# A change to a kernel

A Trainium2 kernel in raw Bass. Each change is traced through the code before it is run; then its result is given, and at the end why.

## The inputs

From the reference program:

~~~python
kernel_name = 'mk_early_fusion_embed_d1_tok_img768_r4_d04811'
~~~

The reference program's inputs, by name, type and shape:

~~~text
x: float32 [32, 3, 224, 224]
x_txt: int32 [32, 128]
itok_BS_0_4095: int32 [32, 128]
L0_tok_ln1_g: float32 [768]
L0_tok_ln1_b: float32 [768]
L0_tok_W_proj: float32 [768, 192]
L0_tok_b_proj: float32 [192]
L0_tok_ln2_g: float32 [192]
L0_tok_ln2_b: float32 [192]
L0_tok_pos_embedding: float32 [1, 197, 192]
L0_tok_cls_token: float32 [1, 1, 192]
L0_txt_token_has_int: float32 [50257]
L0_txt_token_signed_norm: float32 [50257]
L0_txt_token_log_norm: float32 [50257]
L0_txt_token_is_zero: float32 [50257]
L0_txt_token_is_one: float32 [50257]
L0_txt_token_is_pow2: float32 [50257]
L0_txt_var_family_onehot: float32 [1024, 64]
L0_txt_var_family_id: int32 [1024]
L0_txt_var_outer_norm: float32 [1024]
L0_txt_var_inner_norm: float32 [1024]
L0_txt_var_has_outer: float32 [1024]
L0_txt_var_has_inner: float32 [1024]
L0_txt_var_group_id: int32 [1024]
L0_txt_ln_g: float32 [85]
L0_txt_ln_b: float32 [85]
L0_txt_W1: float32 [85, 64]
L0_txt_b1: float32 [64]
L0_txt_W2: float32 [64, 192]
L0_txt_b2: float32 [192]
L0_txt_scale: float32 []
L0_attn_gamma: float32 [192]
L0_attn_W_in: float32 [384, 192]
L0_attn_b_in: float32 [384]
L0_attn_conv_w: float32 [384, 4]
L0_attn_A: float32 [384, 16]
L0_attn_Bp: float32 [384, 16]
L0_attn_C: float32 [384, 16]
L0_attn_W_out: float32 [192, 384]
L0_attn_b_out: float32 [192]
L0_ffn_Ws: float32 [192, 8]
L0_ffn_bs: float32 [8]
L0_ffn_W1: float32 [8, 192, 768]
L0_ffn_b1: float32 [8, 768]
L0_ffn_W2: float32 [8, 768, 192]
L0_ffn_b2: float32 [8, 192]
~~~

## The kernel

This version passes the check below. Parts that the changes do not touch are left out, as marked.

~~~python
from contextlib import ExitStack
import concourse.bass as bass
from concourse import mybir
F32 = mybir.dt.float32
I32 = mybir.dt.int32
ALU = mybir.AluOpType
ACT = mybir.ActivationFunctionType
AX = mybir.AxisListType
B = 32
D = 192
HD = D // 2
IMG, PATCH, CH = 224, 16, 3
GRID = IMG // PATCH
# ... lines 14 to 16 left out
NCHUNK, Q = 4, 82
LP = NCHUNK * Q
CB = B * NCHUNK
# ... lines 20 to 22 left out
HALO = TAPS - 1
W = Q + HALO
EB = 96
NBLK = E // EB
KO = E // 128
GE = 8
# ... lines 29 to 31 left out
NEX, FF = 8, 768
FC = FF // 128
V = 50257
NVAR = 1024
NF = 64
# ... lines 37 to 40 left out
XROWS = NEX * CAP + SPARE * 128
# ... lines 42 to 46 left out
KT = 128
KR = D - KT
# ... lines 49 to 54 left out
def bank(nc, ctx, name, shape):
    t = ctx.enter_context(nc.psum_tensor(name, [128, 512], F32))
    n = 1
    for s in shape[1:]:
        n *= s
    v = t[0:shape[0], 0:n]
    if len(shape) == 3:
        v = v.rearrange("p (a b) -> p a b", a=shape[1])
    return v
def embed_images(nc, io, dr, keep):
    with ExitStack() as ctx:
        def sb(name, shape, dt=F32):
            return ctx.enter_context(nc.sbuf_tensor(name, shape, dt))
        def sem(name):
            return ctx.enter_context(nc.semaphore(name))
        R = GP_ROWS
# ... lines 71 to 80 left out
        b2 = sb("b2", [R, D])
# ... lines 82 to 111 left out
        turned = sem("turned")
# ... lines 113 to 121 left out
        tick = keep["tick"]
# ... lines 123 to 169 left out
        def _(pool):
            pool.memset(keep["ident"][:], 0.0).then_inc(const, 1)
# ... lines 172 to 194 left out
        def _(act):
            for k in range(KC):
                c, p0 = k // 2, (k % 2) * 128
                act.dma_start(wp[:, k, :], wv[c, p0:p0 + 128, :]).then_inc(w_in, 16)
            for tile, name in ((bias1, "L0_tok_b_proj"), (g2, "L0_tok_ln2_g"), (b2, "L0_tok_ln2_b")):
                act.dma_start(tile[:], io[name].partition_broadcast(R)).then_inc(w_in, 16)
            with nc.allow_non_contiguous_dma(reason="per-feature vectors of a few values"):
                for k in range(KC):
                    c, p0 = k // 2, (k % 2) * 128
                    act.dma_start(g1[:, k:k + 1], gv[c, p0:p0 + 128].unsqueeze(1)).then_inc(w_in, 16)
                    act.dma_start(b1[:, k:k + 1], bv[c, p0:p0 + 128].unsqueeze(1)).then_inc(w_in, 16)
# ... lines 206 to 220 left out
            def normalise(g, w, j):
                act.activation(xc[j][:], xg[g % 2][:, :, bass.ds(w * PATCH, PATCH)], ACT.Identity,
                               bias=nb[g % 2][:, bass.ds(w, 1)], scale=rs[g % 2][:, bass.ds(w, 1)]
                               ).then_inc(x_normed, 1)
            def take(i, j):
                act.wait_ge(turned, i + 1)
                act.wait_ge(projected, i + 1)
                act.copy(xt[j][:, 0:3, :], ps_t[j][0][:])
                act.copy(xt[j][:, 3:6, :], ps_t[j][1][:]).then_inc(turned_out, 1)
            act.sem_inc(projected, 2)
# ... lines 231 to 265 left out
        def _(pe):
            def turn(i, j):
# ... lines 268 to 273 left out
                t.then_inc(turned, 1)
# ... lines 275 to 280 left out
            pe.sem_inc(turned_out, 2)
            pe.sem_inc(y_taken, 2)
# ... lines 283 to 297 left out
        def _(dve):
# ... lines 299 to 393 left out
            dve.sem_inc(w_ready, 1)
            dve.wait_ge(bias_mm, 1)
            link(dve.tensor_tensor(bias1[:], bias1[:], ps_b[:], ALU.add))
            for g in range(NGRP):
# ... lines 398 to 403 left out
                for n in range(2):
# ... lines 405 to 411 left out
                    if not g:
                        dve.wait_ge(pos_in, 16 * (GB + 2))
                        part = pos[:, n * GRID // 2:(n + 1) * GRID // 2, :]
# ... lines 415 to 417 left out
                if not g:
                    link(dve.tensor_tensor(cls_row[:, 0:D], cls[:, 0, :], cls[:, 1, :], ALU.add))
                    link(dve.bn_stats(cls_row[:, D:HR], cls_row[:, 0:D]))
                    dve.sem_inc(cls_ok, 1)
# ... lines 422 to 434 left out
def embed_text(nc, io, dr, keep):
    with ExitStack() as ctx:
        def sb(name, shape, dt=F32):
            return ctx.enter_context(nc.sbuf_tensor(name, shape, dt))
        def sem(name):
            return ctx.enter_context(nc.semaphore(name))
# ... lines 441 to 444 left out
        HB = B // NU
# ... lines 446 to 468 left out
        ht = [sb(f"htt{j}", [NF + 1, 4, 128]) for j in range(2)]
        ot = [sb(f"ott{j}", [128, 4, HR]) for j in range(4)]
        w1 = sb("w1t", [FEAT, NF])
        w2 = sb("w2t", [NF + 1, D])
# ... lines 473 to 479 left out
        pp = [bank(nc, ctx, f"pp{j}", [128, 512]) for j in range(2)]
        pt = [bank(nc, ctx, f"pt{j}", [FEAT, 4, 128]) for j in range(2)]
        po = [bank(nc, ctx, f"po{j}", [128, 2, 256]) for j in range(2)]
        ph = [bank(nc, ctx, f"ph{j}", [128, 512]) for j in range(2)]
# ... lines 484 to 495 left out
        turned = sem("t_turned")
        xt_ready = sem("t_xt")
        hid = sem("t_hid")
# ... lines 499 to 511 left out
        def _(sp):
            tables.load(sp)
            sp.dma_start(w1[:], io[T + "W1"]).then_inc(w_in, 16)
            sp.dma_start(w2[0:NF, :], io[T + "W2"]).then_inc(w_in, 16)
            sp.dma_start(w2[NF:NF + 1, :], io[T + "b2"].unsqueeze(0)).then_inc(w_in, 16)
# ... lines 517 to 536 left out
        def _(pool):
# ... lines 538 to 542 left out
            for j in range(2):
                pool.memset(ht[j][NF:NF + 1, :, :], 1.0).then_inc(iot, 1)
# ... lines 545 to 548 left out
        def _(dve):
# ... lines 550 to 564 left out
            def inputs(u):
                s = slice(u * HB, (u + 1) * HB)
                def bc(ap):
                    return ap.unsqueeze(2).to_broadcast([128, HB, NF])
                cols = io64[:, :].unsqueeze(1).to_broadcast([128, HB, NF])
                tt(sel[:, s, 0, :], vri[:, s, 68:69].to_broadcast([128, HB, NF]), cols, ALU.is_equal)
                link(tt(sel[:, s, 1, :], bc(ff[:, s, 1]), cols, ALU.is_equal))
                tt(mo[:, s, 0:NF], vr[:, s, 0:NF], bc(va[:, s]), ALU.mult)
                link(tt(sel[:, s, 1, :], sel[:, s, 1, :], bc(va2[:, s]), ALU.mult))
                tt(mo[:, s, NF:2 * NF], vr[:, s, 0:NF], bc(tlv[:, s]), ALU.mult)
                tt(mo[:, s, 2 * NF:3 * NF], sel[:, s, 1, :], bc(va[:, s]), ALU.mult)
                tt(mo[:, s, 3 * NF:4 * NF], sel[:, s, 1, :], bc(tlv[:, s]), ALU.mult)
# ... lines 577 to 587 left out
            def features(u):
                s = slice(u * HB, (u + 1) * HB)
# ... lines 590 to 618 left out
            def scales(u):
                s = slice(u * HB, (u + 1) * HB)
# ... lines 621 to 637 left out
            ts(w2[:, :], w2[:, :], sc[:, 0:1], None, ALU.mult).then_inc(w2_ready, 1)
# ... lines 639 to 647 left out
        def _(act):
            for u in range(NU):
                s = slice(u * HB, (u + 1) * HB)
                act.activation(ft[:, s, 5:5 + NF + 4], vr[:, s, 0:NF + 4], ACT.Copy).then_inc(ft_copied, 1)
            tables.functions(act)
            act.wait_ge(p_in, 80)
            for k in range(2):
                act.wait_ge(p_turned, k + 1)
                act.activation(wi[0:HD, k, :], ph[k][0:HD, 0:E], ACT.Identity, scale=gam[:, k:k + 1]).then_inc(p_taken, 1)
            for k, n in enumerate((2, KO - 2)):
                act.wait_ge(p_turned, 2 + k + 1)
                act.activation(wo[:, 2 * k:2 * k + n, :].rearrange("p a d -> p (a d)"), ph[k][:, 0:n * D], ACT.Copy
# ... lines 660 to 664 left out
            def normalise(n):
                for b in range(4 * n, 4 * n + 4):
                    a = act.activation(ft[:, b, :], ft[:, b, :], ACT.Identity, scale=ve[:, b:b + 1], bias=nz[:, b:b + 1])
# ... lines 668 to 672 left out
            for m in range(NG4 + 2):
                if m < NG4:
                    act.wait_ge(turned, m + 1)
                    if m >= 2:
                        act.wait_ge(hid, m - 1)
                    act.activation(xt[m % 2][:, :, :], pt[m % 2][:], ACT.Identity, bias=lb[:, 0:1], scale=lg[:, 0:1]
                                   ).then_inc(xt_ready, 1)
                if 1 <= m <= NG4:
                    n = m - 1
                    act.wait_ge(hid, n + 1)
                    if n >= 2:
                        act.wait_ge(outp, 2 * (n - 1))
                    act.activation(ht[n % 2][0:NF, :, :].rearrange("p a b -> p (a b)"), ph[n % 2][0:NF, :], ACT.Gelu,
                                   bias=bb[:, 0:1]).then_inc(ht_ready, 1)
# ... lines 687 to 690 left out
                if m >= 2:
# ... lines 692 to 694 left out
                    for k in range(2):
                        act.wait_ge(outp, 2 * n + k + 1)
                        act.activation(ot[n % 4][:, 2 * k:2 * k + 2, 0:D], po[k][:, :, 0:D], ACT.Copy).then_inc(taken, 1)
        @block.tensor
        def _(pe):
            ident = keep["ident"]
# ... lines 701 to 708 left out
            def turn(n):
# ... lines 710 to 712 left out
                for k in range(4):
                    t = pe.transpose(pt[n % 2][:, k, :], ft[:, 4 * n + k, :], ident[:])
                t.then_inc(turned, 1)
# ... lines 716 to 718 left out
            for k in range(2):
                for m in range(3):
                    t = pe.transpose(ph[k][0:HD, m * 128:(m + 1) * 128], win_row[:, m, k * HD:(k + 1) * HD], ident[:])
                t.then_inc(p_turned, 1)
            for k in range(2):
                pe.wait_ge(p_taken, k + 1)
                for n in range(2 * (2, KO - 2)[k]):
                    t = pe.transpose(ph[k][:, n * HD:(n + 1) * HD],
                                     wout_row[:, n % 2, (2 * k + n // 2) * 128:(2 * k + n // 2 + 1) * 128],
                                     ident[0:HD, 0:HD])
                t.then_inc(p_turned, 1)
            pe.wait_ge(w_in, 16 * 7)
            for m in range(NG4 + 2):
# ... lines 732 to 739 left out
                if 1 <= m <= NG4:
# ... lines 741 to 746 left out
                    pe.matmul(ph[n % 2][0:NF, :], w1[:], xt[n % 2][:, :, :].rearrange("p a b -> p (a b)"), start=True,
                              stop=True).then_inc(hid, 1)
                if m >= 2:
# ... lines 750 to 752 left out
                    for k in range(2):
                        if n:
                            pe.wait_ge(taken, 2 * (n - 1) + k + 1)
                        for q in range(2):
                            a = pe.matmul(po[k][:, q, 0:D], ht[n % 2][:, 2 * k + q, :], w2[:], start=True, stop=True)
                        a.then_inc(outp, 1)
class MixerTables:
    def __init__(self, nc, io, dr, keep, sb, sem):
        self.nc, self.io, self.dr, self.keep = nc, io, dr, keep
        self.abc = sb("abc", [EB, 3, NBLK, NS])
        self.cw = sb("cw", [EB, NBLK, TAPS])
        self.lam = sb("lam", [EB, NBLK, NS])
        self.c2 = sb("c2", [EB, NBLK, NS])
        self.t1 = sb("t1", [EB, NBLK, NS])
        self.lags = sb("lags", [EB, 3, NBLK, NS])
        self.u3 = sb("u3", [EB, NBLK])
        self.ex = sb("ex", [EB, NBLK, NS, Q])
        self.mex = sb("mex", [EB, Q])
        self.kr = sb("kr", [EB, NBLK, KREV])
# ... lines 772 to 779 left out
    def load(self, sp):
        io = self.io
        for n, name in enumerate(["A", "Bp", "C"]):
            sp.dma_start(self.abc[:, n, :, :], io["L0_attn_" + name].rearrange("(k p) n -> p k n", p=EB)
                         ).then_inc(self.arrived, 16)
        sp.dma_start(self.cw[:, :, :], io["L0_attn_conv_w"].rearrange("(k p) n -> p k n", p=EB)).then_inc(self.arrived, 16)
    def store(self, sp):
        dr, keep, out = self.dr, self.keep, self.out
        sp.wait_ge(self.done_k, 1)
        sp.dma_start(dr["kd"].rearrange("(k p) n -> p k n", p=EB), self.kr[:]).then_inc(out, 16)
        sp.dma_start(dr["lamd"].rearrange("(k p n) -> p k n", p=EB, n=NS), self.lam[:]).then_inc(out, 16)
        sp.dma_start(dr["c2d"].rearrange("(k p n) -> p k n", p=EB, n=NS), self.c2[:]).then_inc(out, 16)
# ... lines 792 to 796 left out
    def constants(self, pool):
        keep, iot, mex = self.keep, self.consts, self.mex
# ... lines 799 to 813 left out
        pool.affine_select(out=own[:], in_=own[:], compare_op=ALU.is_ge, fill=0.0, base=0,
                           pattern=[[-NS, GE]], channel_multiplier=1).then_inc(iot, 1)
        pool.wait_ge(iot, 8)
        pool.affine_select(out=own[:], in_=own[:], compare_op=ALU.is_ge, fill=0.0, base=NS - 1,
                           pattern=[[NS, GE]], channel_multiplier=-1).then_inc(iot, 1)
        pool.wait_ge(iot, 9)
    def functions(self, act):
        abc, ex = self.abc, self.ex
# ... lines 822 to 826 left out
        act.activation(ex[:], ex[:], ACT.Exp).then_inc(self.powers, 1)
    def work(self, pool):
        abc, cw, lags, t1, c2, kr, ex, u3 = (self.abc, self.cw, self.lags, self.t1, self.c2, self.kr, self.ex, self.u3)
# ... lines 830 to 836 left out
        def tap(j):
            return cw[:, :, j:j + 1].to_broadcast([EB, NBLK, NS])
# ... lines 839 to 841 left out
        tt(ex[:].rearrange("p k n q -> p (k n) q"),
           self.lam[:].rearrange("p k n -> p (k n)").unsqueeze(2).to_broadcast([EB, NBLK * NS, Q]),
           self.mex[:, :].unsqueeze(1).to_broadcast([EB, NBLK * NS, Q]), ALU.mult).then_inc(self.argument, 1)
# ... lines 845 to 864 left out
        link(tt(ex[:].rearrange("p k n q -> p (k n) q"), ex[:].rearrange("p k n q -> p (k n) q"),
                c2[:].rearrange("p k n -> p (k n)").unsqueeze(2).to_broadcast([EB, NBLK * NS, Q]), ALU.mult))
        n = NS // 2
        while n > 1:
            link(tt(ex[:, :, 0:n, :], ex[:, :, 0:n, :], ex[:, :, n:2 * n, :], ALU.add))
            n //= 2
        link(tt(kr[:, :, 0:Q], ex[:, :, 0, :], ex[:, :, 1, :], ALU.add))
        pool.sem_inc(self.done_k, 1)
def hold(eng, tick):
    eng.sem_inc(tick, 1)
def normalise_in(nc, io, dr, keep, xn):
    with ExitStack() as ctx:
        def sb(name, shape, dt=F32):
            return ctx.enter_context(nc.sbuf_tensor(name, shape, dt))
        def sem(name):
            return ctx.enter_context(nc.semaphore(name))
# ... lines 881 to 890 left out
        pz = [[bank(nc, ctx, f"pz{j}{k}", [HD, 4, CB]) for k in range(2)] for j in range(2)]
# ... lines 892 to 896 left out
        ready = [sem("z_ready0"), sem("z_ready1")]
        turned = [sem("z_turned0"), sem("z_turned1")]
        taken = [sem("z_taken0"), sem("z_taken1")]
        ones = sem("ones4")
        tick = keep["tick"]
# ... lines 902 to 910 left out
        def turned_token(j, k, i):
            return pz[j][k][:, 2 * i:2 * i + 2, :].rearrange("p k (b c) -> p k b c", c=NCHUNK).unsqueeze(4)
# ... lines 913 to 927 left out
        def _(dve):
# ... lines 929 to 958 left out
            def take(m, k):
                dve.wait_ge(turned[1], 2 * m + k + 1)
                hold(dve, tick_d)
# ... lines 962 to 964 left out
            def make(m, k):
# ... lines 966 to 968 left out
                c.then_inc(ready[1], 1)
# ... lines 970 to 976 left out
            for n, (lo, hi) in enumerate(PARTS4):
# ... lines 978 to 991 left out
        def _(act):
            def take(m, k):
                act.wait_ge(turned[0], 2 * m + k + 1)
                hold(act, tick)
                for i in range(2):
                    c = act.activation(scatter_cols(TS * m + 4 * k + i), turned_token(0, k, i), ACT.Copy)
                c.then_inc(taken[0], 1)
            def make(m, k):
                for i in range(2):
                    t = TS * m + 4 * k + i
                    c = act.activation(z[0][k][:, i, :], token(t), ACT.Identity, scale=zs[:, bass.ds(t, 1)],
                                       bias=nz[:, bass.ds(t, 1)])
                c.then_inc(ready[0], 1)
            for n, (lo, hi) in enumerate(PARTS4):
# ... lines 1006 to 1022 left out
        def _(pe):
            def turn(m, j, k):
                pe.wait_ge(ready[j], 2 * m + k + 1)
                pe.wait_ge(taken[j], 2 * m + k + 1)
                for i in range(2):
                    for f in range(2):
                        t = pe.transpose(pz[j][k][:, 2 * i + f, :], z[j][k][:, i, f * HD:(f + 1) * HD], keep["ident"][:])
                t.then_inc(turned[j], 1)
            for j in range(2):
                pe.sem_inc(taken[j], 2)
# ... lines 1033 to 1038 left out
IU = EB // 4
TU = [4] * 10 + [3] * 14
UNITS = XU + IU + len(TU)
XHEAD = 8
NYT = 4
def unit_order(last):
    order = [("I", n) for n in range(IU)]
    if last:
        return order + [("T", n) for n in range(len(TU))]
    order += [("X", n) for n in range(XHEAD)]
    for n in range(len(TU)):
        order += [("T", n), ("X", XHEAD + n)]
    assert len(order) == UNITS and XHEAD + len(TU) == XU
    return order
def mix(nc, io, dr, keep, xn):
    with ExitStack() as ctx:
        def sb(name, shape, dt=F32):
# ... lines 1056 to 1063 stand in the diff
        ht = [sb(f"hs{j}", [128, B, NCHUNK]) for j in range(2)]
        rr = [sb(f"rr{j}", [128, Q]) for j in range(2)]
        bd = [sb(f"bd{j}", [128, GE, Q]) for j in range(2)]
        mc = sb("mc5", [128, NBLK * NG, GE])
        aq = sb("aq5", [128, NBLK * NG])
        yt = [sb(f"yt{j}", [EB, 4, CB]) for j in range(NYT)]
        pa = [bank(nc, ctx, f"pa{j}", [128, 4, 128]) for j in range(4)]
        pst = bank(nc, ctx, "pst", [128, B, NCHUNK])
        pb = [bank(nc, ctx, f"pb{j}", [128, 4, Q]) for j in range(2)]
        setup = sem("set5")
        aq_ok = sem("aq_ok")
# ... lines 1075 to 1077 left out
        free = [sem("free_act"), sem("free_dve")]
# ... lines 1079 to 1084 left out
        added = sem("added")
        step = sem("s5")
        stored = [sem(f"yst{j}") for j in range(NYT)]
        tick = keep["tick"]
# ... lines 1089 to 1095 left out
        def cols(j, e):
            return gp[j][0:W, e * GPW:e * GPW + 128]
        @block.sync
        def _(sp):
            def load(k, g, done=None):
                j = g % 3
                if done is not None:
                    sp.wait_ge(unit, done)
                    hold(sp, tick_s)
                first = k * EB + g * GE
                src = bass.AP(tensor=dr["kd"].tensor, offset=first * KREV, ap=[[1, 96], [KREV, GE], [1, Q]])
                sp.dma_start(gp[j][:, 0:GE * GPW].rearrange("r (e q) -> r e q", q=GPW)[:, :, 0:Q], src
                             ).then_inc(g_in[j], 16)
                lamsrc = bass.AP(tensor=dr["lamd"].tensor, offset=first * NS, ap=[[0, 96], [1, GE * NS]])
                sp.dma_start(lg[j][:], lamsrc).then_inc(g_in[j], 16)
            def body(k, last):
# ... lines 1112 to 1116 left out
                for m, (kind, n) in enumerate(unit_order(last)):
                    if kind == "T":
                        t0 = sum(TU[:n])
                        sp.wait_ge(free[m % 2], start(k) // 2 + m // 2 + 3)
                        hold(sp, tick_s)
                        sp.dma_start(dr["yd"][bass.ds(k * EB, EB), t0 * CB:(t0 + TU[n]) * CB],
                                     yt[n % NYT][:, 0:TU[n], :].rearrange("e t c -> e (t c)")
# ... lines 1124 to 1129 left out
            for j in range(NYT):
                sp.wait_ge(stored[j], 16 * (NBLK * len(TU) // NYT + 1))
        @block.gpsimd
        def _(pool):
            for j in range(3):
                pool.memset(gp[j][:, GE * GPW:], 0.0).then_inc(setup, 1)
            for j in range(2):
                pool.memset(ht[j][:, :, 0], 0.0).then_inc(setup, 1)
            pool.tensor_tensor(mc[:], own[:, :].unsqueeze(1).to_broadcast([128, NBLK * NG, GE]),
                               c2c[:, :].unsqueeze(2).to_broadcast([128, NBLK * NG, GE]), ALU.mult).then_inc(setup, 1)
            pool.wait_ge(setup, 6)
            pool.sem_inc(inter, 4)
            with pool.Fori(0, NBLK) as k:
                for g in range(NG):
                    n = k * NG + g
                    pool.wait_ge(r_ok, n + 1)
                    hold(pool, tick_p)
                    pool.wait_ge(inter, 2 * n + 2)
                    hold(pool, tick_p)
                    pool.tensor_tensor(bd[g % 2][:], rr[g % 2][:, :].unsqueeze(1).to_broadcast([128, GE, Q]),
                                       mc[:, bass.ds(n, 1), :].rearrange("p a e -> p (a e)").unsqueeze(2)
                                       .to_broadcast([128, GE, Q]), ALU.mult).then_inc(bd_ok, 1)
        def read_unit(eng, copy, k, first, m, kind, n):
            who = m % 2
            eng.wait_ge(unit, first + m + 1)
# ... lines 1155 to 1168 stand in the diff
                hold(eng, tick if who == 0 else tick_d)
                copy(yt[q][:, 0:TU[n], :], p[0:EB, 0:TU[n], :]).then_inc(free[who], 1)
        @block.scalar
        def _(act):
            def copy(out, in_):
                return act.activation(out, in_, ACT.Copy)
            def tables(k, g):
                n = k * NG + g
                j = g % 2
                v = g % 3
                act.wait_ge(g_in[v], 32 * (k * (NG // 3) + g // 3 + 1))
                hold(act, tick)
                act.activation(gp[v][:, 0:GE * GPW].rearrange("r (e q) -> r e q", q=GPW)[:, :, Q:GPW],
                               lg[v][:, :].rearrange("r (e n) -> r e n", n=NS), ACT.Exp,
                               scale=sexp[:, 0:1], bias=sexp[:, 1:2]).then_inc(p_ok, 1)
                act.wait_ge(bd_ok, n + 1)
                hold(act, tick)
                act.activation(rr[j][:], texp[:, :], ACT.Exp, scale=lamc[:, bass.ds(n, 1)]).then_inc(r_ok, 1)
            act.activation(aq[:], lamc[:], ACT.Exp, scale=float(Q)).then_inc(aq_ok, 1)
            act.sem_inc(bd_ok, 2)
            act.sem_inc(st_ok, 2)
            for j in range(NYT):
                act.sem_inc(stored[j], 16)
            for m in range(0, XU, 2):
                read_unit(act, copy, 0, 0, m, "X", m)
                if m in (8, 16):
                    tables(0, m // 8 - 1)
            def body(k, last):
                for m, (kind, n) in enumerate(unit_order(last)):
                    if m % 2 == 0:
                        read_unit(act, copy, k, start(k), m, kind, n)
# ... lines 1200 to 1207 left out
        def _(dve):
            def carry(k, g):
# ... lines 1210 to 1213 left out
                hold(dve, tick)
                dve.tensor_copy(ht[j][:, :, 1], pst[:, :, 0]).then_inc(step, 1)
                for c in range(2, NCHUNK):
                    dve.wait_ge(step, 3 * n + c - 1)
                    ins = dve.scalar_tensor_tensor(out=ht[j][:, :, c], in0=ht[j][:, :, c - 1],
                                                   scalar=aq[:, bass.ds(n, 1)], in1=pst[:, :, c - 1],
                                                   op0=ALU.mult, op1=ALU.add)
                    ins.then_inc(step, 1)
                dve.wait_ge(step, 3 * n + 3)
                hold(dve, h_ok)
            def add(k, g):
                n = k * NG + g
                for q in range(2):
                    dve.wait_ge(inter, 2 * n + q + 5)
# ... lines 1228 to 1234 stand in the diff
                read_unit(dve, dve.tensor_copy, 0, 0, m, "X", m)
            def body(k, last):
                for m, (kind, n) in enumerate(unit_order(last)):
                    if m % 2 == 0:
                        continue
                    if m == IU + (1 if last else 5):
                        add(k, NG - 2)
                        add(k, NG - 1)
                    read_unit(dve, dve.tensor_copy, k, start(k), m, kind, n)
                    if kind == "I":
# ... lines 1245 to 1255 left out
        def _(pe):
            ident = keep["ident"]
            def bank(before, m):
                pe.wait_ge(free[m % 2], before // 2 + m // 2 + 1)
                return pa[m % 4]
            def input_unit(k, before, m, n):
                p = bank(before, m)[0:W, :, :].rearrange("w a b -> w (a b)")
                for i in range(4):
                    b, c = divmod(4 * n + i, NCHUNK)
                    for f in range(2):
                        rows = HD + f
                        mm = pe.matmul(p[:, i * EB:(i + 1) * EB], xn[0:rows, f, b, c * Q:c * Q + W],
                                       keep["wi"][0:rows, f, bass.ds(k * EB, EB)],
                                       start=(f == 0), stop=(f == 1))
                mm.then_inc(unit, 1)
            def turn_states(k, g):
                n = k * NG + g
                for who in range(2):
                    pe.wait_ge(s_ok[who], n + 1)
                pe.wait_ge(h_ok, n + 1)
                pe.transpose(pst[:, :, :].rearrange("s b c -> s (b c)"), sm[g % 2][:], ident[:]).then_inc(st_ok, 1)
            def reach(k, g):
# ... lines 1278 to 1280 left out
                for q in range(2):
                    pe.wait_ge(added, 2 * n + q + 1)
                    pe.matmul(pb[q][:].rearrange("c e t -> c (e t)"), ht[g % 2][:].rearrange("s b c -> s (b c)"),
                              bd[g % 2][:, 4 * q:4 * q + 4, :].rearrange("s e t -> s (e t)"),
                              start=True, stop=True).then_inc(inter, 1)
            pe.sem_inc(free[0], 2)
            pe.sem_inc(free[1], 2)
            pe.sem_inc(h_ok, 1)
            pe.sem_inc(added, 2)
# ... lines 1290 to 1292 left out
            def body(k, last):
                for who in range(2):
                    pe.wait_ge(free[who], start(k) // 2 + 2)
                for m, (kind, n) in enumerate(unit_order(last)):
                    if m == IU + (0 if last else 4):
                        reach(k, NG - 2)
                        reach(k, NG - 1)
                    if kind == "X":
                        input_unit(k + 1, start(k), m, n)
                    elif kind == "I":
                        g = n // 2
                        if n % 2 == 0:
                            pe.wait_ge(p_ok, k * NG + g + 1)
# ... lines 1306 to 1312 stand in the diff
                                turn_states(k, g - 1)
                            if g >= 2:
                                reach(k, g - 2)
                            if g == NG - 1:
                                turn_states(k, g)
                    else:
                        if n == 0:
# ... lines 1320 to 1326 stand in the diff
            body(NBLK - 1, True)
def project_route(nc, io, dr, keep, late):
    with ExitStack() as ctx:
        def sb(name, shape, dt=F32):
            return ctx.enter_context(nc.sbuf_tensor(name, shape, dt))
        def sem(name):
            return ctx.enter_context(nc.semaphore(name))
        PG = 4
        TG = 2 * PG
        NFULL = Q // TG
# ... lines 1337 to 1344 left out
        zt = [sb(f"zt6{j}", [HD, 2, 2, CB]) for j in range(2)]
# ... lines 1346 to 1348 left out
        b1row = sb("b1row", [NEX * FC, 128])
# ... lines 1350 to 1357 left out
        ex = sb("ex6", [CB, TG, NEX])
# ... lines 1359 to 1388 left out
        po = [bank(nc, ctx, f"p6{j}", [CB, 2, 256]) for j in range(2)]
        pz = [bank(nc, ctx, f"pz6{j}", [HD, 4, CB]) for j in range(2)]
        pl = [bank(nc, ctx, f"pl{j}", [CB, TG, NEX]) for j in range(3)]
        pr_bank = bank(nc, ctx, "pr", [CB, 512])
        pr = pr_bank[:, 0:NEX * TG]
        pc = pr_bank[:, 0:NEX]
        pb1 = pr_bank[:, NEX * TG:NEX * TG + NEX * FC]
# ... lines 1396 to 1407 left out
        zt_ok = sem("zt_ok6")
# ... lines 1409 to 1426 left out
        tick = keep["tick"]
        tick_s = keep["tick_s"]
        tick_p = keep["tick_p"]
        wl = keep["wl"]
        block = ctx.enter_context(nc.Block())
        mu, rs = keep["mu"], keep["rs"]
        w1, w2, b1, b2 = late["w1"], late["w2"], late["b1"], late["b2"]
# ... lines 1434 to 1438 left out
        def empty_rows(eng, experts):
            eng.wait_ge(xs_z, 2)
            eng.wait_ge(tail_ok, 1)
            for e in experts:
                first = eng.value_load(ei[0:1, e:e + 1], min_val=0, max_val=XROWS - 128)
                eng.dma_start(dr["xs"][bass.ds(first, 128), :], xs0[:]).then_inc(emptied, 16)
        @block.sync
        def _(sp):
# ... lines 1447 to 1449 left out
            def load(p, q):
                sp.wait_ge(h_done, p + 1)
                hold(sp, tick_s)
                sp.dma_start(yt[q][:], ydv[:, :, bass.ds(Q - 2 - 2 * p, 2), :]).then_inc(y_in[q], 16)
                sp.dma_start(hb[q][:], hv[:, bass.ds(2 * p, 2), 0:D]).then_inc(y_in[q], 16)
            sp.sem_inc(h_done, 4)
            def expert_weights(e):
                sp.dma_start(w1[:, bass.ds(e * WE, FF)],
                             w1v[bass.ds(e, 1), 0:KT, :].rearrange("e p f -> (e p) f")).then_inc(wl, 16)
                rest = w1v[bass.ds(e, 1), KT:D, :].rearrange("e p (i h f) -> (e p) i h f", h=2, f=128)
                for h in range(2):
                    sp.dma_start(w1[h * KR:(h + 1) * KR, bass.ds(e * WE + FF, FF // 2)]
                                 .rearrange("p (i f) -> p i f", f=128), rest[:, :, h, :]).then_inc(wl, 16)
                sp.dma_start(w2[:, :, bass.ds(e * D, D)],
                             w2v[bass.ds(e, 1), :, :].rearrange("e (k p) d -> p (e k) d", p=128)).then_inc(wl, 16)
# ... lines 1465 to 1477 left out
        def _(pool):
# ... lines 1479 to 1488 left out
            pool.sem_inc(row_free, 3)
            def scatter(g, j, n, reused=True):
                pool.wait_ge(rows_ok, g + 2)
                hold(pool, tick_p)
# ... lines 1493 to 1496 left out
                if reused:
                    pool.wait_ge(sent, 16 * TG * g + 16 * n)
                    hold(pool, row_free)
# ... lines 1500 to 1506 left out
        def _(act):
# ... lines 1508 to 1515 left out
            act.dma_start(b2[:, :], io["L0_ffn_b2"].rearrange("e d -> (e d)").partition_broadcast(128)).then_inc(wl, 16)
            def residual(g, q):
                act.wait_ge(y_in[q], 32 * (g + 1))
                hold(act, tick)
                for k in range(2):
                    t = 2 * (PG * g + q) + k
                    a = act.activation(hb[q][:, k, :], hb[q][:, k, :], ACT.Identity,
                                       scale=s1[:, bass.ds(t, 1)], bias=s2[:, bass.ds(t, 1)])
                a.then_inc(hb_ok, 1)
            def take(p, j):
                act.wait_ge(tz, p + 1)
                act.wait_ge(lg_ok, p + 1)
                act.activation(zt[j][:].rearrange("d a k c -> d (a k) c"), pz[j][:], ACT.Copy).then_inc(zt_ok, 1)
# ... lines 1529 to 1531 left out
            def exp_of(g, n):
                act.wait_ge(d_ok, g + 1)
                act.activation(ex[:, 0:n, :], dl[:, 0:n, :], ACT.Exp).then_inc(ex_ok, 1)
            def body(g, par, first):
                for q in range(PG):
                    residual(g, q)
                    if not (first and q == 0):
                        take(PG * g + q - 1, (q - 1) % 2)
                    if not first and q == 0:
                        root_of(g - 1, TG)
                    if not first and q == 2:
                        exp_of(g - 1, TG)
            act.sem_inc(lg_ok, 2)
# ... lines 1545 to 1556 left out
        def _(pe):
            ident, ones = keep["ident"], keep["ones"]
# ... lines 1559 to 1566 left out
            def turn(p, par, q):
                pe.wait_ge(h_done, p + 5)
                pe.wait_ge(zt_ok, p + 1)
                for i in range(2):
                    for k in range(2):
                        t = pe.transpose(pz[q % 2][:, 2 * i + k, :], row[par][:, 2 * q + i, k * HD:(k + 1) * HD], ident[:])
                t.then_inc(tz, 1)
            def logits(p, g, par, q):
                pe.wait_ge(zt_ok, p + 3)
                pe.wait_ge(l_taken, g + 1)
                for i in range(2):
                    for k in range(2):
                        m = pe.matmul(pl[par][:, 2 * q + i, :], zt[q % 2][:, i, k, :], ws[:, k, :],
# ... lines 1580 to 1586 left out
            def body(g, par, first):
                for q in range(PG):
# ... lines 1589 to 1592 left out
                    elif not first:
# ... lines 1594 to 1596 left out
                    elif not first:
                        logits(p - 2, g - 1, (par - 1) % 3, PG - 2 + q)
                    if q == 2 and not first:
# ... lines 1600 to 1604 left out
            pe.transpose(pb1[:, :], b1row[:], ident[0:NEX * FC, 0:NEX * FC]).then_inc(wsum, 1)
            pe.sem_inc(zt_ok, 2)
            pe.sem_inc(l_taken, 3)
# ... lines 1608 to 1620 left out
        def _(dve):
# ... lines 1622 to 1647 left out
            dve.sem_inc(tab_ok, 1)
# ... lines 1649 to 1680 left out
            def route2(g, par, n, t0, mask, c):
                def bc(a):
# ... lines 1683 to 1689 left out
                tt(lo[:, 0:n, :], pl[par][:, 0:n, :], bc(sd[:, 0:n]), ALU.mult).then_inc(l_taken, 1)
# ... lines 1691 to 1693 left out
                tt(dl[:, 0:n, :], lo[:, 0:n, :], bc(mx[:, 0:n]), ALU.subtract).then_inc(d_ok, 1)
# ... lines 1695 to 1705 left out
            def route3(g, par, n, t0, c):
# ... lines 1707 to 1713 left out
                c(g, dve.tensor_reduce(ssum[:, 0:n], ex[:, 0:n, :], AX.X, ALU.add))
# ... lines 1715 to 1720 left out
            def body(g, par, first):
                c = Chain()
                finish(g, par, 0)
                if not first:
# ... lines 1725 to 1727 left out
                if not first:
# ... lines 1729 to 1731 left out
                if not first:
# ... lines 1733 to 1735 left out
            dve.sem_inc(rows_ok, 1)
# ... lines 1737 to 1747 left out
            dve.sem_inc(cnt_in, 1)
# ... lines 1749 to 1760 left out
            ts(late["te"][:], tsum[:], float(NEX - 1), None, ALU.min)
            link(tt(tst[:], tie[:], tst[:], ALU.subtract))
            link(ts(tsum[:], tsum[:], float(CAP), None, ALU.mult))
            link(stt(out=late["tb"][:], in0=tst[:], scalar=128.0, in1=tsum[:], op0=ALU.mult, op1=ALU.add))
def experts(nc, io, dr, keep, late, out):
    with ExitStack() as ctx:
        def sb(name, shape, dt=F32):
            return ctx.enter_context(nc.sbuf_tensor(name, shape, dt))
        def sem(name):
            return ctx.enter_context(nc.semaphore(name))
        w1, w2, b1, b2, te = late["w1"], late["w2"], late["b1"], late["b2"], late["te"]
        xr = [sb(f"xr{j}", [128, ROW]) for j in range(NB)]
# ... lines 1773 to 1786 stand in the diff
        zt_ok = sem("zt7_ok")
        hid = sem("hid7")
        act_ok = sem("act7")
        wc_ok = sem("wc_ok")
        y_ok = sem("y7_ok")
        y_b = sem("y7_b")
        o_ok = sem("o7_ok")
        sent = keep["outputs_sent"]
        tick = keep["tick"]
        tickp = keep["tick_p"]
# ... lines 1797 to 1810 left out
        def _(sp):
            def load(i, j, use):
                first = sp.value_load(late["tb"][0:1, bass.ds(i, 1)], min_val=0, max_val=XROWS - 128)
                sp.wait_ge(o_ok, i + 1)
                hold(sp, tick_s)
                sp.dma_start(xr[j][:], dr["xs"][bass.ds(first, 128), :]).then_inc(x_in[j], 16)
            sp.sem_inc(o_ok, NB)
            steps(sp, load)
        @block.gpsimd
        def _(pool):
            bound = pool.to_reg(B * L - 1)
            def send(i, j, use):
                pool.wait_ge(o_ok, i + NB + 1)
                hold(pool, tickp)
                pool.indirect_dma_start(out, bass.IndirectOffsetOnAxis(ap=oi[j][:, 0:1], axis=0), ob[j][:], None,
                                        bounds_check=bound, oob_is_err=False).then_inc(sent[j], 16)
            steps(pool, send)
            for j in range(NB):
                pool.wait_ge(sent[j], 16 * len(range(j, N, NB)))
# ... lines 1830 to 1874 stand in the diff
            def body(i, j, use):
                if not isinstance(i, int) or i < N - 1:
                    normal(i + 1, (j + 1) % NB, use + (j + 1) // NB)
# ... lines 1878 to 1885 stand in the diff
            steps(dve, body)
            finish(N - 1, (N - 1) % NB, (N - 1) // NB)
        @block.tensor
        def _(pe):
# ... lines 1890 to 1927 stand in the diff
            second(N - 1, (N - 1) % NB)
WLOADS = 16 * (4 * NEX + 1)
def build(nc, io, out):
    def dram(name, shape):
        return nc.dram_tensor(name, shape, F32).ap()
    dr = {"h0": dram("h0", (B * LP, HR)), "xs": dram("xs", (XROWS, ROW)), "var_tab": dram("var_tab", (NVAR, 70)),
          "kd": dram("kd", (E, KREV)), "lamd": dram("lamd", (E * NS,)), "c2d": dram("c2d", (E * NS,)),
          "yd": dram("yd", (E, Q * CB))}
    with ExitStack() as ctx:
        def sb(name, shape, dt=F32):
            return ctx.enter_context(nc.sbuf_tensor(name, shape, dt))
        keep = {"ident": sb("ident", [128, 128]), "before": sb("before", [128, 128]), "ones": sb("ones", [128, 128]),
# ... lines 1940 to 1942 left out
                "texp": sb("texp", [128, Q]), "sexp": sb("sexp", [96, 2]), "own": sb("own", [128, GE]),
                "wl": ctx.enter_context(nc.semaphore("expert_weights_in")),
                "tick": ctx.enter_context(nc.semaphore("tick")), "tick_s": ctx.enter_context(nc.semaphore("tick_s")),
                "tick_p": ctx.enter_context(nc.semaphore("tick_p")), "tick_d": ctx.enter_context(nc.semaphore("tick_d")),
                "gathered": ctx.enter_context(nc.semaphore("gathered")),
                "scattered": ctx.enter_context(nc.semaphore("scattered")),
                "outputs_sent": [ctx.enter_context(nc.semaphore(f"outputs_sent{j}")) for j in range(NB)]}
        with ExitStack() as early:
            def esb(name, shape, dt=F32):
                return early.enter_context(nc.sbuf_tensor(name, shape, dt))
# ... lines 1953 to 1956 left out
        with nc.sbuf_tensor("xn", [HD + 1, 2, B, HALO + LP], F32) as xn:
            normalise_in(nc, io, dr, keep, xn)
            mix(nc, io, dr, keep, xn)
        late = {"w1": sb("w1e", [128, NEX * WE]), "b1": sb("b1e", [128, NEX * FC]), "w2": sb("w2e", [128, FC, NEX * D]),
                "b2": sb("b2e", [128, NEX * D]), "te": sb("te", [1, NTILE], I32),
# ... lines 1962 to 1982 left out
~~~

## The check

Each version is built for the chip and then run in the instruction-level simulator with its race detector on. The run must end, and the outputs must be finite and agree with the reference within bounds. A version can fail by a data race, a semaphore race, a deadlock, NaN or inf, wrong values, a read of memory that it has not written, or a refusal by the build. The simulator fills memory that was never written with NaN and refuses most reads of bytes that still belong to an earlier tile.

## Change 1, to the kernel above

~~~diff
--- before.py
+++ after.py
@@ -1056,8 +1056,8 @@
             return ctx.enter_context(nc.sbuf_tensor(name, shape, dt))
         def sem(name):
             return ctx.enter_context(nc.semaphore(name))
-        x = sb("x5", [W, CB, EB])
-        y = sb("y5", [CB, EB, Q])
+        x = sb("x5", [W, EB, CB])
+        y = sb("y5", [CB, Q, EB])
         gp = [sb(f"gp{j}", [96, GE * GPW + 32]) for j in range(3)]
         lg = [sb(f"lg{j}", [96, GE * NS]) for j in range(3)]
         sm = [sb(f"sm{j}", [CB, GE * NS]) for j in range(2)]
@@ -1155,14 +1155,15 @@
             hold(eng, tick if who == 0 else tick_d)
             p = pa[m % 4]
             if kind == "X":
-                copy(x[:, 4 * n:4 * n + 4, :].rearrange("w c e -> w (c e)"),
-                     p[0:W, :, :].rearrange("w a b -> w (a b)")[:, 0:4 * EB]).then_inc(free[who], 1)
+                copy(x[:, :, 4 * n:4 * n + 4],
+                     p[0:W, :, :].rearrange("w a b -> w (a b)")[:, 0:4 * EB].rearrange("w (c e) -> w e c", e=EB)
+                     ).then_inc(free[who], 1)
             elif kind == "I":
                 g = n // 2
                 eng.wait_ge(st_ok, k * NG + g + 1)
                 copy(sm[g % 2][:, (n % 2) * 64:(n % 2) * 64 + 64].rearrange("c (e n) -> c e n", n=NS),
                      p[:, :, Q:GPW]).then_inc(s_ok[who], 1)
-                copy(y[:, 4 * n:4 * n + 4, :], p[:, :, 0:Q]).then_inc(free[who], 1)
+                copy(y[:, :, 4 * n:4 * n + 4], p[:, :, 0:Q].rearrange("c e q -> c q e")).then_inc(free[who], 1)
             else:
                 q = n % NYT
                 eng.wait_ge(stored[q], 16 * (k * (len(TU) // NYT) + n // NYT + 1))
@@ -1228,7 +1229,8 @@
                     dve.wait_ge(free[q], k * (UNITS // 2) + XU // 2 + g + 3)
                     hold(dve, tick)
                     e0 = g * GE + 4 * q
-                    dve.tensor_tensor(y[:, e0:e0 + 4, :], y[:, e0:e0 + 4, :], pb[q][:], ALU.add).then_inc(added, 1)
+                    here = y[:, :, e0:e0 + 4]
+                    dve.tensor_tensor(here, here, pb[q][:].rearrange("c e q -> c q e"), ALU.add).then_inc(added, 1)
             dve.wait_ge(setup, 6)
             dve.wait_ge(aq_ok, 1)
             for m in range(1, XU, 2):
@@ -1306,7 +1308,7 @@
                         p = bank(start(k), m)
                         for i in range(4):
                             e = 4 * (n % 2) + i
-                            mm = pe.matmul(p[:, i, :], x[:, :, g * GE + e], cols(g % 3, e), start=True, stop=True)
+                            mm = pe.matmul(p[:, i, :], x[:, g * GE + e, :], cols(g % 3, e), start=True, stop=True)
                         mm.then_inc(unit, 1)
                         if n % 2:
                             if g >= 1:
@@ -1320,7 +1322,7 @@
                             pe.wait_ge(added, 2 * (k * NG + NG) + 2)
                         p = bank(start(k), m)
                         for i in range(TU[n]):
-                            tr = pe.transpose(p[0:EB, i, :], y[:, :, sum(TU[:n]) + i], ident[:])
+                            tr = pe.transpose(p[0:EB, i, :], y[:, sum(TU[:n]) + i, :], ident[:])
                         tr.then_inc(unit, 1)
             with pe.Fori(0, NBLK - 1) as k:
                 body(k, False)
@@ -1773,14 +1775,15 @@
         z = [sb(f"z7{j}", [128, D + KR]) for j in range(NB)]
         zt = [sb(f"zt7{j}", [128, 2, 128]) for j in range(NB)]
         wc = [sb(f"wc{j}", [128, WE]) for j in range(NB)]
+        w2c = [sb(f"w2c{j}", [128, FC, D]) for j in range(2)]
         bc = [sb(f"bc{j}", [128, FC]) for j in range(NB)]
         ht = [sb(f"ht7{j}", [128, FC, 128]) for j in range(NB)]
         ob = [sb(f"ob{j}", [128, D]) for j in range(NB)]
         yb = [sb(f"yb{j}", [128, D]) for j in range(NB)]
         oi = [sb(f"oi{j}", [128, 1], I32) for j in range(NB)]
-        pz = bank(nc, ctx, "pz7", [128, 2, 128])
-        ph = [[bank(nc, ctx, f"ph7{t}{h}", [128, FC // 2, 128]) for h in range(2)] for t in range(2)]
-        py = bank(nc, ctx, "py7", [128, D])
+        pz = [bank(nc, ctx, f"pz7{h}", [128, 2, KR]) for h in range(2)]
+        ph = [bank(nc, ctx, f"ph7{c}", [128, 2, 128]) for c in range(4)]
+        py = [bank(nc, ctx, f"py7{h}", [128, D]) for h in range(2)]
         x_in = [sem(f"x7_in{j}") for j in range(NB)]
         z_ok = sem("z7_ok")
         turned = sem("t7")
@@ -1830,45 +1833,51 @@
         @block.scalar
         def _(act):
             def take(i, j):
-                act.wait_ge(turned, i + 3)
-                act.wait_ge(hid, 2 * i + 2)
-                act.activation(zt[j][:], pz[:], ACT.Copy).then_inc(zt_ok, 1)
+                act.wait_ge(turned, 2 * i + 6)
+                act.wait_ge(hid, 10 * i + 10)
+                for h in range(2):
+                    act.activation(zt[j][:, :, h * KR:(h + 1) * KR], pz[h][:], ACT.Copy).then_inc(zt_ok, 1)
             def body(i, j, use):
+                ex = act.value_load(te[0:1, bass.ds(i, 1)], min_val=0, max_val=NEX - 1)
+                act.wait_ge(y_ok, 2 * i + 2)
+                hold(act, tick)
+                act.copy(w2c[j % 2][:], w2[:, :, bass.ds(ex * D, D)]).then_inc(act_ok, 1)
                 if not isinstance(i, int) or i < N - 1:
                     take(i + 1, (j + 1) % NB)
-                act.wait_ge(y_ok, i + 1)
-                for h in range(2):
-                    act.wait_ge(hid, 2 * i + h + 5)
-                    for k in range(FC // 2):
-                        c = 2 * k + h
-                        a = act.activation(ht[j][:, c, :], ph[j % 2][h][:, k, :], ACT.Gelu, bias=bc[j][:, c:c + 1])
-                    a.then_inc(act_ok, 1)
+                for chunks, ready in (((0, 1, 4, 5), 28), ((2, 3), 30)):
+                    act.wait_ge(hid, 10 * i + ready)
+                    for c in chunks:
+                        act.activation(ht[j][:, c, :], ph[c % 4][:, c // 4, :], ACT.Gelu, bias=bc[j][:, c:c + 1]
+                                       ).then_inc(act_ok, 1)
             act.activation(ht[0][:, 0, 0:1], keep["ident"][:, 0:1], ACT.Gelu)
-            act.sem_inc(hid, 4)
+            act.sem_inc(hid, 20)
+            act.wait_ge(keep["wl"], WLOADS)
             take(0, 0)
             steps(act, body)
         @block.vector
         def _(dve):
             def normal(i, j, use):
                 dve.wait_ge(x_in[j], 16 * (use + 1))
-                dve.wait_ge(turned, i + 1)
+                dve.wait_ge(turned, 2 * i + 2)
                 dve.tensor_scalar(z[j][:, 0:D], xr[j][:, 0:D], xr[j][:, D:D + 1], xr[j][:, D + 1:D + 2],
                                   ALU.subtract, ALU.mult).then_inc(z_ok, 1)
                 dve.tensor_scalar(z[j][:, D:D + KR], xr[j][:, KT:D], xr[j][:, D:D + 1], xr[j][:, D + 1:D + 2],
                                   ALU.subtract, ALU.mult).then_inc(z_ok, 1)
             def finish(i, j, use):
                 ex = dve.value_load(te[0:1, bass.ds(i, 1)], min_val=0, max_val=NEX - 1)
-                dve.wait_ge(y_ok, i + 3)
-                dve.tensor_tensor(yb[j][:], py[:], b2[:, bass.ds(ex * D, D)], ALU.add).then_inc(y_b, 1)
+                dve.wait_ge(y_ok, 2 * i + 6)
+                dve.tensor_tensor(yb[j][:], py[0][:], b2[:, bass.ds(ex * D, D)], ALU.add).then_inc(y_b, 1)
                 if not isinstance(use, int) or use > 0:
                     dve.wait_ge(sent[j], 16 * use)
                 dve.tensor_copy(oi[j][:], xr[j][:, ROW - 1:ROW].bitcast(I32))
-                dve.wait_ge(y_b, i + 2)
+                dve.wait_ge(y_b, 2 * i + 3)
+                dve.tensor_tensor(yb[j][:], yb[j][:], py[1][:], ALU.add).then_inc(y_b, 1)
+                dve.wait_ge(y_b, 2 * i + 4)
                 dve.scalar_tensor_tensor(out=ob[j][:], in0=yb[j][:], scalar=xr[j][:, D + 2:D + 3], in1=xr[j][:, 0:D],
                                          op0=ALU.mult, op1=ALU.add).then_inc(o_ok, 1)
             def stage_weights(i, j):
                 ex = dve.value_load(te[0:1, bass.ds(i, 1)], min_val=0, max_val=NEX - 1)
-                dve.wait_ge(hid, 2 * i + 2)
+                dve.wait_ge(hid, 10 * i + 10)
                 hold(dve, tick_d)
                 dve.tensor_copy(bc[j][:], b1[:, bass.ds(ex * FC, FC)]).then_inc(wc_ok, 1)
                 dve.tensor_copy(wc[j][:], w1[:, bass.ds(ex * WE, WE)]).then_inc(wc_ok, 1)
@@ -1878,8 +1887,8 @@
                     stage_weights(i + 1, (j + 1) % NB)
                 if not isinstance(i, int) or i > 0:
                     finish(i - 1, (j - 1) % NB, use - (1 if j == 0 else 0))
-            dve.sem_inc(y_ok, 2)
-            dve.sem_inc(y_b, 1)
+            dve.sem_inc(y_ok, 4)
+            dve.sem_inc(y_b, 2)
             dve.wait_ge(keep["wl"], WLOADS)
             normal(0, 0, 0)
             stage_weights(0, 0)
@@ -1890,38 +1899,59 @@
             ident = keep["ident"]
             def turn(i, j):
                 pe.wait_ge(z_ok, 2 * i + 2)
-                pe.wait_ge(zt_ok, i + 1)
+                pe.wait_ge(zt_ok, 2 * i + 2)
                 for k in range(2):
-                    t = pe.transpose(pz[:, k, :], z[j][:, k * KT:(k + 1) * KT], ident[:])
-                t.then_inc(turned, 1)
+                    for h in range(2):
+                        r = slice(h * KR, (h + 1) * KR)
+                        t = pe.matmul(pz[h][:, k, :], z[j][r, k * KT:(k + 1) * KT], ident[r, r],
+                                      start=True, stop=True, skip_group_check=True)
+                        if k == 1:
+                            t.then_inc(turned, 1)
             def second(i, j):
-                ex = pe.value_load(te[0:1, bass.ds(i, 1)], min_val=0, max_val=NEX - 1)
-                pe.wait_ge(act_ok, 2 * i + 6)
-                pe.wait_ge(y_b, i + 1)
+                pe.wait_ge(act_ok, 7 * i + 14)
+                pe.wait_ge(y_b, 2 * i + 2)
                 for k in range(FC):
-                    m = pe.matmul(py[:], ht[j][:, k, :], w2[:, k, bass.ds(ex * D, D)], start=(k == 0),
-                                  stop=(k == FC - 1))
-                m.then_inc(y_ok, 1)
+                    for h in range(2):
+                        r = slice(h * KR, (h + 1) * KR)
+                        m = pe.matmul(py[h][:], ht[j][r, k, :], w2c[j % 2][r, k, :], start=(k == 0),
+                                      stop=(k == FC - 1))
+                        if k == FC - 1:
+                            m.then_inc(y_ok, 1)
+            def first(j, c, part, h, start, stop):
+                r = slice(h * KR, (h + 1) * KR)
+                f = c * 128 if part == 0 else FF + (c // 2) * 128
+                return pe.matmul(ph[c % 4][:, c // 4, :], wc[j][r, f:f + 128], zt[j][r, part, :],
+                                 start=start, stop=stop, skip_group_check=True)
             def body(i, j, use):
-                pe.wait_ge(zt_ok, i + 2)
+                pe.wait_ge(zt_ok, 2 * i + 4)
                 pe.wait_ge(wc_ok, 2 * i + 2)
-                pe.wait_ge(act_ok, 2 * i + 2)
-                for c in range(FC):
-                    pe.matmul(ph[j % 2][c % 2][:, c // 2, :], wc[j][:, c * 128:(c + 1) * 128], zt[j][:, 0, :],
-                              start=(c < 2), stop=False, skip_group_check=True)
-                for c in range(FC):
-                    p0, f0 = (c % 2) * KR, FF + (c // 2) * 128
-                    m = pe.matmul(ph[j % 2][c % 2][:, c // 2, :], wc[j][p0:p0 + KR, f0:f0 + 128],
-                                  zt[j][p0:p0 + KR, 1, :], start=False, stop=True, skip_group_check=True)
-                    if c >= FC - 2:
-                        m.then_inc(hid, 1)
+                pe.wait_ge(act_ok, 7 * i + 5)
+                for part in range(2):
+                    for c in (0, 4):
+                        m0 = first(j, c, part, 0, c + part == 0, False)
+                        m1 = first(j, c + 1, part, 1, c + part == 0, False)
+                m0.then_inc(hid, 1)
+                m1.then_inc(hid, 1)
+                pe.wait_ge(act_ok, 7 * i + 7)
+                for part in range(2):
+                    m0 = first(j, 2, part, 0, part == 0, False)
+                    m1 = first(j, 3, part, 1, part == 0, False)
+                m0.then_inc(hid, 1)
+                m1.then_inc(hid, 1)
+                pe.wait_ge(hid, 10 * i + 22)
+                for c in (0, 4):
+                    first(j, c + 1, 0, 0, False, True).then_inc(hid, 1)
+                    first(j, c, 0, 1, False, True).then_inc(hid, 1)
+                pe.wait_ge(hid, 10 * i + 24)
+                first(j, 3, 0, 0, False, True).then_inc(hid, 1)
+                first(j, 2, 0, 1, False, True).then_inc(hid, 1)
                 if not isinstance(i, int) or i < N - 1:
                     turn(i + 1, (j + 1) % NB)
                 if not isinstance(i, int) or i > 0:
                     second(i - 1, (j - 1) % NB)
-            pe.sem_inc(zt_ok, 1)
-            pe.sem_inc(turned, 2)
-            pe.sem_inc(act_ok, 4)
+            pe.sem_inc(zt_ok, 2)
+            pe.sem_inc(turned, 4)
+            pe.sem_inc(act_ok, 7)
             pe.wait_ge(keep["wl"], WLOADS)
             turn(0, 0)
             steps(pe, body)
~~~

### Trace

1. Hunks in order.
- `x5` becomes [W, EB, CB]; `y5` becomes [CB, Q, EB]; sizes unchanged.
- `read_unit`: strided writes into `x` and `y`, rearranged PSUM reads.
- `add`: view `y[:, :, e0:e0+4]`, `pb` rearranged.
- mix PE: `x[:, e, :]` as stationary; `y[:, t, :]` as transpose input.
- experts allocation: new `w2c` (two slots, 4608 B each); `pz` 2 banks, `ph` 4, `py` 2.
- ACT: `take` copies two banks; new `w2c` copy; Gelu per chunk; `act_ok` 7 per trip; `hid` preload 20; `wl` wait.
- DVE: waits rescaled; second add of `py[1]`; preloads `y_ok` 4, `y_b` 2.
- PE: `turn`, `second`, `first` split into 64-row halves; `hid` 10 per trip; preloads 2, 4, 7.

2. Mix layouts. The copy writes `x[:, :, 4n:4n+4]`, shape [W, 96, 4], from "w (c e) -> w e c", also [W, 96, 4]; `input_unit` puts chunk i at columns i*EB, which matches. `x[:, g*GE+e, :]` is [W, 128]. `y[:, :, 4n:4n+4]` is [128, 82, 4] against "c e q -> c q e". `y[:, t, :]` is [128, 96], transposed to `p[0:EB, i, :]`. Same elements, same waits; every later dim steps within a partition.

3. PSUM: 2+4+2 = 8 banks, the number a partition has; `bank` is scoped to the function's `ctx`. SBUF grows by 9216 B; NB and WE are left out, so no total can be formed.

4. `turn` values. KR = 64. `pz[h][:, k, :]` = `z[r, k*128:(k+1)*128]`.T @ `ident[r, r]`, shape [128, 64]: token half h transposed. Both operands start at partition 64h. `z` has 256 columns, all written by `normal`. k=1's `start=True` clears bits only, so k=0's data stays. `take` places half h at `zt[:, :, h*64:]`, rebuilding the old layout. Each row tile has its own bank.

5. `turned`, `zt_ok`. Preload 4; after `turn(i)` the value is 2i+6, which `take(i)` waits for. `normal(i)` waits 2i+2, so `turn(i-2)` is done. `zt_ok` preload 2: `turn(i)` waits 2i+2 (both copies of `take(i-1)`), body waits 2i+4 (`take(i)`). Each has one producing engine.

6. Accumulation in `first`. Bank 0 holds c=0 and 4, bank 1 holds c=1 and 5.
- Phase 1: c=0 part0 h0 (start), c=1 part0 h1 (start), c=4 part0 h0, c=5 part0 h1; then part 1 of all four. c=4 and 5 find cleared bits and overwrite, as the Trainium skill's page "PSUM — Partial Sum Buffer" allows for disjoint columns.
- Part 1 uses h = c%2 and column FF+(c//2)*128, the old p0 and f0.
- Phase 3 adds part0 h0 for c=1,5 and h1 for c=0,4; phase 4 does so for 3 and 2.
Every chunk gets three terms, 64+64+64 = 192 features.

7. Do different row tiles meet in one bank? Phases 1 and 2 keep h0 on banks 0, 2 and h1 on banks 1, 3. The swap follows `pe.wait_ge(hid, 10*i+22)` and `10*i+24`. Base at trip i is 20+10i: 22 is phase 1 complete, 24 phase 2. MATMULs finish in program order ("TensorE: Matmul & The Clock Gate"), so increments on c=4,5 cover c=0,1. Next trip swaps back: it waits `act_ok` 7i+5, which follows Gelus that waited on `hid` 28 of the earlier trip. Closed by those waits.

8. `act_ok`. Preload 7; trip i base 7+7i; order: `w2c` copy (+1), Gelu 0,1,4,5 (+2..+5), Gelu 2,3 (+6,+7). PE trip i waits 7i+5 = base(i-1)+5: banks 0,1 are read. 7i+7: banks 2,3 are read. Trip 0 needs 5 and 7, met by the preload. `second(i)` waits 7i+14, all of trip i, including `w2c`. Gelu waits 10i+28 (phase 3 done) and 10i+30 (phase 4). While ACT reads banks 0,1, PE writes only 2,3 or `pz`/`py`.

9. Slot reuse by `hid`. `take(i)` and `stage_weights(i)` wait 10i+10 = end of trip i-2 (20+10(i-1)), matching the old 2i+2 with preload 4. `bc[j]` reuse against the Gelus: `stage_weights(i)` knows PE trip i-2 ended, which waited `act_ok` 7(i-2)+7, all Gelus of trip i-3. That suffices for NB ≥ 3; NB is left out. The old code gave only trip i-4 there (2i+2, preload 4), so the new bound is tighter. ACT reads `bc` after `hid`, which follows PE's `wc_ok` wait.

10. `w2c[j % 2]`. ACT trip i waits `y_ok` 2i+2; preload 4, after `second(m)` 2m+6, so `second(i-2)` is done. `second(i-1)` may still run, reading slot ((i-1)%NB)%2. With odd NB = 3: trip 2 uses slot 0, trip 3 (j=0) also slot 0, overwriting what `second(2)` reads, issued only in PE trip 3. NB is left out, but the passing code indexed `ph[j % 2]` with j the same slot index, waiting only for trip i-2's Gelus; an odd NB would have collided there too. That constrains NB to even, and with step 9's i-4 bound, to 4. Slots then alternate. `w2` is read after the new `wl` wait. `te` read by ACT's `value_load` was written in the previous block, as for DVE.

11. `second`/`finish`. h0 into `py[0]`, h1 into `py[1]`, each with start at k=0; sum covers 128 rows. `finish(i)` waits 2i+6. `y_b` preload 2: first add gives 2i+3, second 2i+4; both same-engine reads of `yb` are guarded. `second(i)` waits 2i+2 = both adds of `finish(i-1)`, freeing both banks. The first add writes `yb[j]` last read NB trips before, ordering unchanged. Each add has one PSUM input. `ht[j]` is overwritten after the `y_ok` wait at the top of body.

12. Deadlock? Trip 0: `turn(0)`, `take(0)` (turned 6, hid 10), PE body 0, `turn(1)`; ACT copies `w2c` (y_ok 2), `take(1)` needs turned 8, hid 20, then Gelus. Trip 2: ACT waits `y_ok` 6 = `second(0)`, in PE trip 1 after `turn(2)`, which needs `zt_ok` 6 from `take(1)` and `z_ok` from `normal(2)`; it needs `act_ok` 14 from ACT trip 0. All earlier. `second(1)` in PE trip 2 needs `y_b` 4 from `finish(0)` in DVE trip 1, needing `y_ok` 6. Last trip: `second(N-1)` then `finish(N-1)`. No cycle.

13. Semaphore ambiguity. Waits at partial counts: `hid` 22, 24, 28; `act_ok` 7i+5; `y_b` 2i+3; each from a single in-order engine. `hid` preload comes from ACT: PE's first `hid` increment follows `zt_ok` 4 from `take(0)`, issued after the preload. `act_ok` preload precedes `turn(0)`, which ACT awaits before its increments. `y_ok` and `y_b` preloads precede `normal(0)`. ACT's `wait_ge(y_ok, 2)` can be met only by the preload, since `second(0)` needs ACT trip 0.

14. Weighing. No certain fault was found. The riskiest new accesses are the row-tile swap in `ph`, closed by `pe.wait_ge(hid, 10*i+22)` and `+24`, and `w2c[j % 2]`, closed by `act.wait_ge(y_ok, 2*i+2)` given even NB. Residual risk lies in SBUF space and builder checks on the register-offset copy. The forecast is a pass.

Verdict before the run: it passes the check (chance of passing: 72 in 100).

### Result

The version passed the check.

## Why change 1 passed

A near version failed with a data race:

~~~text
PsumBankConflict: PSUM bank conflict (core 0): Activation READ(ph70) and the earlier PE WRITE(ph70) both use PSUM bank 2, partitions 0-31, and nothing orders them: the earlier instruction is PE instruction #6439 and engine Activation is only synchronized with PE instructions through #6437.
Prior Instruction I-12738 :  PE Matmult out=[dt.float32@ph70_set+128:[[512, 128], [1, 128]]] in=[dt.float32@zt70_set+16384:[[256, 64], [1, 128]], dt.float32@wc0_set+74240:[[1152, 64], [1, 128]]] start_tensor_calc=False stop_tensor_calc=True tile_size=(64, 128) tile_position=(64, 0)  update:S[hid7]++1
[cut]
~~~

From that version to this one:

~~~diff
--- before.py
+++ after.py
@@ -1845,7 +1845,7 @@
                 if not isinstance(i, int) or i < N - 1:
                     take(i + 1, (j + 1) % NB)
-                for n, c0 in enumerate((0, 4, 2)):
-                    act.wait_ge(hid, 10 * i + 2 * n + 26)
-                    for c in (c0, c0 + 1):
+                for chunks, ready in (((0, 1, 4, 5), 28), ((2, 3), 30)):
+                    act.wait_ge(hid, 10 * i + ready)
+                    for c in chunks:
                         act.activation(ht[j][:, c, :], ph[c % 4][:, c // 4, :], ACT.Gelu, bias=bc[j][:, c:c + 1]
                                        ).then_inc(act_ok, 1)
~~~

The weakest place is the Gelu reads of `ph`. `ph[c % 4][:, c // 4, :]` puts chunks 0 and 4 in `ph70`, and chunks 1 and 5 in `ph[1]`. In trip 0, `hid` starts at 20 and reaches 24 after the first two phases. The closing matmuls then give 25 (chunk 1), 26 (chunk 0), 27 (chunk 5) and 28 (chunk 4).

The near version read chunks 0 and 1 at `10 * i + 2 * n + 26`, which is 26 for n = 0. Chunk 0 was complete, but chunk 4 could still be landing in the same bank. The message shows that write: I-12738 outputs to `ph70_set+128`, at `tile_position=(64, 0)`, with weights at 74240 = 64 × 1152 + 512, the columns of chunk 4. It is PE #6439, while Activation was synchronized only through #6437.

The rule comes from the Trainium skill's page "PSUM — Partial Sum Buffer", and the message agrees: two engines must not use one bank and quadrant at once, even on disjoint columns. The passing version holds all four chunks until `act.wait_ge(hid, 10 * i + ready)` with `ready` 28. TensorE returns to those banks only after `pe.wait_ge(act_ok, 7 * i + 5)`. A chip run is not run.

The trace in hindsight. Step 8 decided it: `hid` 10i+28 closes both shared banks.

Step 5, "Each has one producing engine": `zt_ok` is preloaded by TensorE and incremented by ScalarE; `take(0)` awaiting `turn(0)` orders them.

Step 9, "old code gave only trip i-4": it gave trip i-3, since the earlier `finish(i-3)` waited for `second(i-3)`, which waited for those Gelus. The bound is unchanged, not "tighter".

Step 10, "to 4": the printed lines give only even and at least 4. Steps 9 and 10 rested on left-out `NB` and `steps`, step 3 on `NB` and `WE`.

The pass settles, for the check, SBUF space, the register-offset copy and the `w2c` slot reuse.

To carry over. When a change packs several matmul outputs into one PSUM bank and quadrant, check that the reader's wait count covers the last matmul that TensorE issues there before it waits for the reader, not only the last one into the columns it reads.
